# A change to a kernel

A Trainium2 kernel in Tile for eight cores. Each change is traced through the code before it is run; then its result is given, and at the end why.

## The inputs

From the reference program:

~~~python
kernel_name = 'mk_seq_postln_d1_jaxref_r8_02c4b4'
_drawn_inputs = setup_float32
def setup_float32(seed: int=0):
    np.random.seed(seed)
    _w = jnp.asarray
    def _L0_attn_setup():
        import jax, jax.numpy as jnp
        import numpy as np
        DIM = 128
        HEADS = 16
        DIM_HEAD = DIM // HEADS
        LATENT = DIM // 4
        SCALE = DIM_HEAD ** (-0.5)
        key = jax.random.key(0)
        ks = jax.random.split(key, 8)
        B, S = (2, 256)
        init = lambda k, shape, fan_in: jax.random.normal(k, shape, jnp.float32) * fan_in ** (-0.5)
        return {'x': jax.random.normal(ks[0], (B, S, DIM), jnp.float32), 'Wq': init(ks[1], (DIM, DIM), DIM), 'bq': jnp.zeros((DIM,), jnp.float32), 'Wl': init(ks[2], (DIM, LATENT), DIM), 'bl': jnp.zeros((LATENT,), jnp.float32), 'Wk': init(ks[3], (LATENT, DIM), LATENT), 'bk': jnp.zeros((DIM,), jnp.float32), 'Wv': init(ks[4], (LATENT, DIM), LATENT), 'bv': jnp.zeros((DIM,), jnp.float32), 'Wo': init(ks[5], (DIM, DIM), DIM), 'bo': jnp.zeros((DIM,), jnp.float32)}
    _L0_attn_in = _L0_attn_setup()
    def _L0_ffn_setup():
        import jax, jax.numpy as jnp
        import numpy as np
        B, L, H, E, FF, C = (4, 256, 128, 8, 512, 2)
        key = jax.random.key(0)
        ks = jax.random.split(key, 6)
        s = 0.02
        return {'x': jax.random.normal(ks[0], (B, L, H), dtype=jnp.float32), 'Wg': jax.random.normal(ks[1], (H, E), dtype=jnp.float32) * s, 'W1': jax.random.normal(ks[2], (E, H, FF), dtype=jnp.float32) * s, 'b1': jnp.zeros((E, FF), dtype=jnp.float32), 'W2': jax.random.normal(ks[3], (E, FF, H), dtype=jnp.float32) * s, 'b2': jnp.zeros((E, H), dtype=jnp.float32)}
    _L0_ffn_in = _L0_ffn_setup()
    _d = {'L0_attn_x': _L0_attn_in['x'], 'L0_attn_Wq': _L0_attn_in['Wq'], 'L0_attn_bq': _L0_attn_in['bq'], 'L0_attn_Wl': _L0_attn_in['Wl'], 'L0_attn_bl': _L0_attn_in['bl'], 'L0_attn_Wk': _L0_attn_in['Wk'], 'L0_attn_bk': _L0_attn_in['bk'], 'L0_attn_Wv': _L0_attn_in['Wv'], 'L0_attn_bv': _L0_attn_in['bv'], 'L0_attn_Wo': _L0_attn_in['Wo'], 'L0_attn_bo': _L0_attn_in['bo'], 'L0_ffn_Wg': _L0_ffn_in['Wg'], 'L0_ffn_W1': _L0_ffn_in['W1'], 'L0_ffn_b1': _L0_ffn_in['b1'], 'L0_ffn_W2': _L0_ffn_in['W2'], 'L0_ffn_b2': _L0_ffn_in['b2']}
    _x0 = _d['L0_attn_x']
    _d['L0_attn_x'] = jax.random.normal(jax.random.fold_in(jax.random.key(0), 1), (16, 256, 128), dtype=_x0.dtype)
    del _x0
    return _d
def setup_float32(seed=0):
    import zlib
    import numpy as np
    out = dict(_drawn_inputs(seed))
    spreads = {'L0_attn_bq': (0.0, 0.436),
     'L0_attn_bl': (0.0, 0.1),
     'L0_attn_bk': (0.0, 0.8),
     'L0_attn_bv': (0.0, 0.1),
     'L0_attn_bo': (0.0, 0.1),
     'L0_ffn_b1': (0.0, 0.427),
     'L0_ffn_b2': (0.0, 0.1)}
    factors = {}
    for name, (base, spread) in spreads.items():
        noise = np.random.default_rng([zlib.crc32(name.encode()), seed]).standard_normal(out[name].shape)
        drawn = base * np.exp(spread * noise) if base else spread * noise
        out[name] = jnp.asarray(drawn.astype(out[name].dtype))
    for name, factor in factors.items():
        out[name] = (out[name] * factor).astype(out[name].dtype)
    return out
def setup_inputs():
    return {k: jnp.asarray(v).astype(jnp.bfloat16) for k, v in setup_float32(0).items()}
~~~

## The kernel

This version passes the check below. Parts that the changes do not touch are left out, as marked.

~~~python
import numpy as np
import ml_dtypes
import concourse.bass as bass
from concourse import mybir
from concourse.libnrt import CoreAddress, get_dma_mask_from_physical, logical_to_physical_core_id
BF16 = mybir.dt.bfloat16
FP16 = mybir.dt.float16
F32 = mybir.dt.float32
ALU = mybir.AluOpType
ACTF = mybir.ActivationFunctionType
AX = mybir.AxisListType
ET = mybir.EngineType
DIM = 128
NH = 16
DH = 8
LAT = 32
E = 8
FF = 512
K_SEL = 1024
EPS = 1e-5
SCALE = DH ** -0.5
NCAND = 16
SAFE = 72.0
NITER = 6
GROUPS = [list(range(8))]
def input_shard_spec():
    return {"L0_attn_x": (("core_a", "core_b", "hbm"), None, None)}
# ... lines 28 to 44 left out
def kernel(tc, ins, outs):
# ... lines 46 to 52 left out
    NCF = cf_np.shape[1]
    with tc.sbuf_pool(name="w", bufs=1) as wp, tc.sbuf_pool(name="work", bufs=4) as kp, \
            tc.psum_pool(name="small", bufs=1) as smp, tc.manual_schedule(engines={ET.PE, ET.Activation, ET.DVE, ET.Pool, ET.SP}):
        a2a_in = wp.tile([128, 512], F32, name="a2a_in")
        a2a_out = wp.tile([128, 512], F32, name="a2a_out")
        tau_all = wp.tile([128, 8, 1], F32, name="tau_all")
        o_mine = [wp.tile([128, 2, 128], BF16, name=f"o_mine{b}") for b in range(2)]
        o_all = [wp.tile([128, 8, 256], BF16, name=f"o_all{b}") for b in range(2)]
        with tc.collective(replica_groups=GROUPS, shared_outs=[a2a_out[:], tau_all[:], o_all[0][:], o_all[1][:]],
                           sems=4) as cc:
            s_a2a, s_tau, *s_out = cc.sems
            x_sb = wp.tile([128, 4, 128], BF16, name="x_sb")
            identt = wp.tile([128, 128], BF16, name="identt")
            ident = identt[:]
            heads = wp.tile([128, 128], BF16, name="heads")
            hm = wp.tile([128, NH], F32, name="hm")
            vmask = wp.tile([128, 4], F32, name="vmask")
            wl = wp.tile([128, 128], BF16, name="wl")
            wq = wp.tile([128, 128], BF16, name="wq")
            wk = wp.tile([128, 128], BF16, name="wk")
            wv = wp.tile([128, 128], BF16, name="wv")
            bl = wp.tile([128, 1], BF16, name="bl")
            bq = wp.tile([128, 1], BF16, name="bq")
            bo = wp.tile([128, 128], BF16, name="bo")
            wo = wp.tile([128, 128], BF16, name="wo")
            cf = wp.tile([128, NCF], F32, name="cf")
            m16 = wp.tile([128, NCAND], FP16, name="m16")
            wg = wp.tile([128, E], BF16, name="wg")
            wg0 = wp.tile([128, E], BF16, name="wg0")
            w1 = wp.tile([128, E, FF], BF16, name="w1")
            w10 = wp.tile([128, E, FF], BF16, name="w10")
            w2 = wp.tile([128, E, 4, 128], BF16, name="w2")
            b2z = wp.tile([128, 4, 128], BF16, name="b2z")
            dum = wp.tile([1, 8], F32, name="dum")
            onesb = wp.tile([128, 128], BF16, name="onesb")
            km = wp.tile([128, 2, 4, 256], BF16, name="km")
# ... lines 89 to 100 left out
            def xload(eng, b):
                eng.dma_start(out=x_sb[:, 2 * b:2 * b + 2, :], in_=x_d[b].rearrange("(p i) d -> p i d", i=2))
# ... lines 103 to 121 left out
            gbh = wp.tile([128, 128], BF16, name="gbh")
            gb = wp.tile([128, 4, E], F32, name="gb")
            mhalf = wp.tile([128, 4], F32, name="mhalf")
            half = wp.tile([128, 1], F32, name="half")
            latT = wp.tile([128, 512], BF16, name="latT")
            vaug = wp.tile([128, 4, NH, DH + 1], BF16, name="vaug")
            ht = wp.tile([128, 4, 128], BF16, name="ht")
# ... lines 129 to 146 left out
            for g in range(2):
                es = slice(4 * g, 4 * g + 4)
                nc.sync.dma_start(out=w1[1:128, es, :], in_=W1[es, 1:128, :].rearrange("e h f -> h e f"))
                nc.sync.dma_start(out=w10[1:128, es, :],
                                  in_=W1[es, 0:1, :].rearrange("e h f -> h e f").broadcast_to([127, 4, FF]))
            for g in range(2):
                es = slice(4 * g, 4 * g + 4)
# ... lines 154 to 156 left out
            xT = wp.tile([128, 512], BF16, name="xT")
            qT = wp.tile([128, 512], BF16, name="qT")
            qm = wp.tile([128, 2, 4, 256], BF16, name="qm")
            h_sb = wp.tile([128, 4, 128], BF16, name="h_sb")
            hT = wp.tile([128, 4, 128], BF16, name="hT")
            def tok(b):
                return slice(b * 256, (b + 1) * 256)
            def warm(n, tag):
                w_ps = smp.tile([128, 128], F32, name="w_ps", tag=tag)
                for _ in range(n):
                    nc.tensor.matmul(w_ps[:], lhsT=onesb[:], rhs=onesb[:], start=True, stop=True)
            def proj_x(b, tag):
                t_ps = smp.tile([128, 256], BF16, name="t_ps", tag=tag)
                for i in range(2):
                    nc.tensor.transpose(t_ps[:, i * 128:(i + 1) * 128], x_sb[:, 2 * b + i, :], ident)
                nc.vector.tensor_copy(xT[:, tok(b)], t_ps[:])
            def proj_lat(b, tag):
                lat_ps = smp.tile([128, 256], F32, name="lat_ps", tag=tag)
                nc.tensor.matmul(lat_ps[:], lhsT=wl[:], rhs=xT[:, tok(b)], start=True, stop=True)
                nc.vector.tensor_scalar(latT[:, tok(b)], lat_ps[:], bl[:], None, op0=ALU.add)
            def mul_q(b, dst):
                nc.tensor.matmul(dst, lhsT=wq[:], rhs=xT[:, tok(b)], start=True, stop=True)
            def proj_q(b, dst, eng):
                if eng is nc.scalar:
                    nc.scalar.activation(qT[:, tok(b)], dst, ACTF.Identity, bias=bq[:])
                else:
                    nc.vector.tensor_scalar(qT[:, tok(b)], dst, bq[:], None, op0=ALU.add)
            def proj_k(b, dst):
                nc.tensor.matmul(dst, lhsT=wk[:], rhs=latT[:, tok(b)], start=True, stop=True)
            def rows_k(b, src, r, eng):
                rows = slice(32 * r, 32 * r + 32)
                if eng is nc.scalar:
                    nc.scalar.copy(km[rows, b, r, :], src[rows, :])
                else:
                    nc.vector.tensor_copy(km[rows, b, r, :], src[rows, :])
            def mask_q(b, v):
                nc.vector.tensor_scalar(qm[:, b, v, :], qT[:, tok(b)], vmask[:, v:v + 1], None, op0=ALU.mult)
            def proj_v(b, tag):
                v_ps = smp.tile([128, 2, 128], F32, name="v_ps", tag=tag)
                for i in range(2):
                    t = 2 * b + i
                    nc.tensor.matmul(v_ps[:, i, :], lhsT=latT[:, t * 128:(t + 1) * 128], rhs=wv[:],
                                     start=True, stop=True)
                nc.vector.tensor_copy(vaug[:, 2 * b:2 * b + 2, :, 0:DH],
                                      v_ps[:].rearrange("p t (h d) -> p t h d", h=NH))
            UNITS = [(b, jb, rp, vp) for b in range(2) for rp in range(2) for vp in range(2) for jb in range(2)]
            s_tiles, p_tiles, pvs = {}, {}, {}
            def scores(g):
                b, jb, rp, vp = UNITS[g]
                s_ps = bigp.tile([128, 2, 2, 256], F32, name="s_ps", tag="bg")
                s_tiles[g] = s_ps
                for ri in range(2):
                    nc.tensor.matmul(s_ps[:, ri], lhsT=km[:, b, 2 * rp + ri, jb * 128:(jb + 1) * 128],
                                     rhs=qm[:, b, 2 * vp:2 * vp + 2, :], start=True, stop=True)
            def expo(g):
                pt = kp.tile([128, 2, 2, 256], BF16, name="pt")
                p_tiles[g] = pt
                nc.scalar.activation(pt[:], s_tiles.pop(g)[:], ACTF.Exp, scale=SCALE)
            def pvmul(g):
# ... lines 216 to 218 left out
                if first:
                    pvs[b] = smp.tile([128, 2, NH, DH + 1], F32, name="pv", tag="B" if b == 0 else "A")
                pv, pt = pvs[b], p_tiles.pop(g)
                for ri in range(2):
                    for vi in range(2):
                        h = 4 * (2 * rp + ri) + 2 * vp + vi
                        for ib in range(2):
                            nc.tensor.matmul(pv[:, ib, h, :], lhsT=pt[:, ri, vi, ib * 128:(ib + 1) * 128],
                                             rhs=vaug[:, blk, h, :], start=first, stop=(jb == 1),
                                             skip_group_check=True)
                            first = False
            ats, ys, mvs, rss, bnd_ps = {}, {}, {}, {}, {}
            at_all = wp.tile([128, 2, 2, 128], BF16, name="at_all")
            def att_norm(b, rp, n=1):
                pv, H2 = pvs[b], n * NH // 2
                hs = slice(rp * NH // 2, rp * NH // 2 + H2)
                rec = kp.tile([128, 2, H2], F32, name="rec")
                nc.vector.reciprocal(rec[:], pv[:, :, hs, DH])
                nc.vector.tensor_tensor(at_all[:, b].rearrange("p i (h d) -> p i h d", h=NH)[:, :, hs, :],
                                        pv[:, :, hs, 0:DH],
                                        rec[:].unsqueeze(3).broadcast_to([128, 2, H2, DH]), op=ALU.mult)
            def att_res(b, tag):
                yx = smp.tile([128, 260], F32, name="y_ps", tag=tag)
                bnd_ps[b] = yx
                y_ps = yx[:, 0:256].rearrange("p (i d) -> p i d", i=2)
                ys[b] = y_ps
                for i in range(2):
                    nc.tensor.matmul(y_ps[:, i, :], lhsT=ident, rhs=x_sb[:, 2 * b + i, :], start=(i == 0), stop=False,
                                     skip_group_check=True)
                    nc.tensor.matmul(y_ps[:, i, :], lhsT=onesb[:], rhs=bo[:], start=False, stop=False,
                                     skip_group_check=True)
            def att_T(b, tag):
                aT_ps = smp.tile([128, 2, 128], BF16, name="aT_ps", tag=tag)
                for i in range(2):
                    nc.tensor.transpose(aT_ps[:, i, :], at_all[:, b, i, :], ident)
                aT = kp.tile([128, 2, 128], BF16, name="aT")
                nc.vector.tensor_copy(aT[:], aT_ps[:])
                ats[b] = aT
            def att_out(b):
                aT = ats.pop(b)
                for i in range(2):
                    nc.tensor.matmul(ys[b][:, i, :], lhsT=aT[:, i, :], rhs=wo[:], start=False, stop=True,
                                     skip_group_check=True)
            def ln_stats(src, key):
                st = kp.tile([128, 2, 6], F32, name="st")
                mv = kp.tile([128, 2, 2], F32, name="mv")
                for i in range(2):
                    nc.vector.bn_stats(st[:, i, :], src[:, i, :])
                for i in range(2):
                    nc.vector.bn_aggr(mv[:, i, :], st[:, i, :])
                ve = kp.tile([128, 2], F32, name="ve")
                nc.vector.tensor_scalar(ve[:], mv[:, :, 1], EPS, None, op0=ALU.add)
                rs = kp.tile([128, 2], F32, name="rs")
                nc.gpsimd.tensor_tensor(rs[:], ve[:], mhalf[:, 0:2], op=ALU.pow)
                mvs[key], rss[key] = mv, rs
            def att_ht(b):
                for i in range(2):
                    nc.vector.tensor_scalar(ht[:, 2 * b + i, 1:128], ys[b][:, i, 1:128], mvs[b][:, i, 0:1],
                                            rss[b][:, i:i + 1], op0=ALU.subtract, op1=ALU.mult)
            def att_h(b):
                for i in range(2):
                    nc.vector.tensor_scalar(h_sb[:, 2 * b + i, :], ys[b][:, i, :], mvs[b][:, i, 0:1],
                                            rss[b][:, i:i + 1], op0=ALU.subtract, op1=ALU.mult)
            def ht_T(b, tag):
                hT_ps = smp.tile([128, 2, 128], BF16, name="hT_ps", tag=tag)
                for i in range(2):
                    nc.tensor.transpose(hT_ps[:, i, :], ht[:, 2 * b + i, :], ident)
                nc.vector.tensor_copy(hT[:, 2 * b:2 * b + 2, :], hT_ps[:])
            hTf = hT[:].rearrange("p t k -> p (t k)")
            def logits(b, tag):
                l_ps = smp.tile([128, 256], F32, name="l_ps", tag=tag)
                nc.tensor.matmul(l_ps[:], lhsT=wgr[:].rearrange("p e c -> p (e c)"), rhs=hTf[:, tok(b)],
                                 start=True, stop=True)
                nc.vector.tensor_copy(a2a_in[:, tok(b)], l_ps[:])
            lt = wp.tile([128, 4, E], F32, name="lt")
            lts = {}
            def logits_T(t):
                if t == 0:
                    lts[0] = smp.tile([128, 4, E], F32, name="lt_ps", tag="A")
                nc.tensor.matmul(lts[0][:, t, :], lhsT=a2a_in[:, t * 128:(t + 1) * 128],
                                 rhs=identf.rearrange("p (e c) -> p e c", c=NCAND)[:, :, 0],
                                 start=True, stop=True)
                if t == 3:
                    nc.vector.tensor_copy(lt[:], lts[0][:])
            wgp = wp.tile([128, E], BF16, name="wgp")
            wgr = wp.tile([128, E, NCAND], BF16, name="wgr")
            w1p = wp.tile([128, E, FF], BF16, name="w1p")
            sq = wp.tile([128, E], BF16, name="sq")
            bnd2 = wp.tile([128, 1], F32, name="bnd2")
            bnd = wp.tile([128, 1], F32, name="bnd")
            off = wp.tile([128, 1 + NITER], F32, name="off")
            stp = wp.tile([128, NITER, NCAND + 1], F32, name="stp")
            def prep_gate():
                nc.vector.tensor_sub(wgp[:], wg[:], wg0[:])
                nc.vector.tensor_copy(wgr[:], wgp[:].unsqueeze(2).broadcast_to([128, E, NCAND]))
                nc.vector.tensor_mul(sq[:], wg[:], wg[:])
            def prep_norm(tag):
                nrm_ps = smp.tile([128, E], F32, name="nrm_ps", tag=tag)
                nc.tensor.matmul(nrm_ps[:], lhsT=onesb[:], rhs=sq[:], start=True, stop=True)
                nc.vector.tensor_reduce(bnd2[:], nrm_ps[:], axis=AX.X, op=ALU.max)
                nc.vector.tensor_scalar(bnd2[:], bnd2[:], 128.0 * 1.05, 1e-12, op0=ALU.mult, op1=ALU.add)
                nc.gpsimd.tensor_tensor(bnd[:], bnd2[:], half[:], op=ALU.pow)
            def prep_steps():
                nc.vector.tensor_scalar(off[:], cf[:, C0:C1], bnd[:], None, op0=ALU.mult)
                nc.vector.tensor_scalar(stp[:, :, 0:NCAND], cf[:, C1:C2].rearrange("p (i c) -> p i c", c=NCAND),
                                        bnd[:], None, op0=ALU.mult)
            def prep_w1(e):
                nc.gpsimd.tensor_sub(w1p[:, e, :], w1[:, e, :], w10[:, e, :])
            FU = [(b, e) for b in range(2) for e in range(E)]
            u_tiles, h_tiles, y2s = {}, {}, {}
            ysb = wp.tile([128, E, 4, 128], BF16, name="ysb")
            def ffn1(f, half_):
                b, e = FU[f]
                if half_ == 0:
                    u_tiles[f] = fp.tile([128, 4, 256], F32, name="u_ps", tag="u")
                for c in (2 * half_, 2 * half_ + 1):
                    nc.tensor.matmul(u_tiles[f][:, c, :], lhsT=w1p[:, e, c * 128:(c + 1) * 128], rhs=hTf[:, tok(b)],
                                     start=True, stop=True)
            def gelu(f):
                hid = kp.tile([128, 4, 256], BF16, name="hid")
                h_tiles[f] = hid
                nc.scalar.activation(hid[:], u_tiles.pop(f)[:], ACTF.Gelu)
            def ffn2(f, i):
                b, e = FU[f]
                if i == 0:
                    y2s[f] = fp.tile([128, 2, 128], F32, name="y2", tag="y2")
                hid = h_tiles[f]
                for c in range(4):
                    nc.tensor.matmul(y2s[f][:, i, :], lhsT=hid[:, c, i * 128:(i + 1) * 128], rhs=w2[:, e, c, :],
                                     start=(c == 0), stop=(c == 3))
            def ffn_ev(f):
                b, e = FU[f]
                y2 = y2s.pop(f)
                if f in GATED:
                    for i in range(2):
                        nc.scalar.activation(ysb[:, e, 2 * b + i, :], y2[:, i, :], ACTF.Copy,
                                             scale=gb[:, 2 * b + i, e:e + 1])
                elif f % 4 == 3:
                    nc.scalar.copy(ysb[:, e, 2 * b:2 * b + 2, :], y2[:])
                else:
                    nc.vector.tensor_copy(ysb[:, e, 2 * b:2 * b + 2, :], y2[:])
            cmp = wp.tile([128, 512], FP16, name="cmp")
            srch = {}
            def search_init():
                n_ps = smp.tile([128, NCAND + 1], F32, name="n_ps", tag="B")
                nc.vector.memset(n_ps[:, NCAND:NCAND + 1], 1e9)
                srch["n"] = n_ps
                srch["cand"] = off[:, 0:1]
            def search_count(it):
                cnt = kp.tile([128, 1], FP16, name="cnt")
                with nc.allow_low_precision(reason="counts up to 512 are exact in fp16"):
                    nc.vector.tensor_scalar(cmp[:], a2a_out[:], srch["cand"], 0.0, op0=ALU.is_ge, op1=ALU.add,
                                            accum_out=cnt[:])
                srch["cnt"] = cnt
                nc.vector.tensor_add(stp[:, it, NCAND:NCAND + 1], srch["cand"], off[:, it + 1:it + 2])
            def search_sum(it):
                nc.tensor.matmul(srch["n"][:, 0:NCAND], lhsT=srch["cnt"][:].broadcast_to([128, 128]), rhs=m16[:],
                                 start=True, stop=True)
            def search_update(it):
                ge = kp.tile([128, NCAND + 1], F32, name="ge")
                cand = kp.tile([128, 1], F32, name="cand")
                nc.vector.scalar_tensor_tensor(ge[:], srch["n"][:], float(K_SEL) - 0.5, stp[:, it, :],
                                               op0=ALU.is_ge, op1=ALU.mult, accum_out=cand[:])
                srch["cand"] = cand[:]
            def search_send():
                inc = cc.remote_dma_broadcast_einops(tau_all[:], srch["cand"], remote_sem=s_tau,
                                                     repeat="R p f -> S p R f")
                cc.wait_inc(s_tau, inc, acquire=[tau_all[:]])
            sg = wp.tile([128, 4, E], F32, name="sg")
            gT = wp.tile([128, 128], BF16, name="gT")
            zs = {}
            def gate_sig():
                nc.scalar.activation(sg[:], lt[:], ACTF.Tanh, scale=0.5)
                nc.vector.tensor_scalar(sg[:], sg[:], 0.5, 0.5, op0=ALU.mult, op1=ALU.add)
            def gates():
                gm = wp.tile([128, 4, E], F32, name="gm")
                nc.vector.tensor_tensor(gm[:], lt[:], tau_all[:].rearrange("p r f -> p (r f)").unsqueeze(1).broadcast_to([128, 4, E]), op=ALU.is_ge)
                nc.vector.tensor_tensor(gb[:], gm[:], sg[:], op=ALU.mult)
                nc.gpsimd.tensor_copy(gbh[:, 0:32].rearrange("p (t e) -> p t e", e=E), gb[:])
            def gates_T():
                gT_ps = smp.tile([128, 128], BF16, name="gT_ps", tag="A")
                nc.tensor.transpose(gT_ps[:], gbh[:], ident)
                nc.vector.tensor_copy(gT[:], gT_ps[:])
            dgs = {}
            def diag(t, e, eng):
                dg = dgp.tile([128, 128], BF16, name="dg", tag=f"dg{t}_{e}")
                dgs[t, e] = dg
                if eng == "v":
                    nc.vector.tensor_scalar(dg[:], ident, gb[:, t, e:e + 1], None, op0=ALU.mult)
                elif eng == "p":
                    nc.gpsimd.tensor_scalar(dg[:], ident, gb[:, t, e:e + 1], 1.0, op0=ALU.mult, op1=ALU.mult)
                else:
                    nc.scalar.activation(dg[:], ident, ACTF.Copy, scale=gb[:, t, e:e + 1])
            def comb_start(b, tag):
                z_ps = smp.tile([128, 2, 128], F32, name="z_ps", tag=tag)
                zs[b] = z_ps
                for i in range(2):
                    t = 2 * b + i
                    nc.tensor.matmul(z_ps[:, i, :], lhsT=ident, rhs=h_sb[:, t, :], start=(i == 0), stop=False,
                                     skip_group_check=True)
                    nc.tensor.matmul(z_ps[:, i, :], lhsT=gT[:], rhs=b2z[:, t, :], start=False, stop=False,
                                     skip_group_check=True)
            def comb(b, i, e, last):
                t = 2 * b + i
                lhsT = ident if 8 * b + e in GATED else dgs[t, e][:]
                nc.tensor.matmul(zs[b][:, i, :], lhsT=lhsT, rhs=ysb[:, e, t, :], start=False, stop=last,
                                 skip_group_check=True)
            nbs = {}
            def final_bias(b):
                nm = kp.tile([128, 2], F32, name="nm")
                nc.vector.tensor_scalar(nm[:], mvs[2 + b][:, :, 0], -1.0, None, op0=ALU.mult)
                nb = kp.tile([128, 2], F32, name="nb")
                nc.gpsimd.tensor_tensor(nb[:], nm[:], rss[2 + b][:], op=ALU.mult)
                nbs[b] = nb
            def final(b, i, on_act):
                z, mv, rs = zs[b], mvs[2 + b], rss[2 + b]
                if on_act:
                    nc.scalar.activation(o_mine[b][:, i, :], z[:, i, :], ACTF.Identity, scale=rs[:, i:i + 1],
                                         bias=nbs[b][:, i:i + 1])
                else:
                    nc.vector.tensor_scalar(o_mine[b][:, i, :], z[:, i, :], mv[:, i, 0:1], rs[:, i:i + 1],
                                            op0=ALU.subtract, op1=ALU.mult)
            def phys(arm, r):
                return logical_to_physical_core_id(arm.logical - arm.logical % 8 + r, arm.node_id_4)
            def deliver():
                ov = out[:, :, :].rearrange("(r b) (p i) d -> b p r (i d)", r=8, b=2, i=2)
                for arm in tc.SwitchCoreId([ET.Pool, ET.SP, ET.Activation], n=512):
                    me = arm.logical % 8
                    if me == 0:
                        for b in range(2):
                            nc.scalar.dma_start(out=ov[b][:, 0], in_=o_mine[b][:].rearrange("p t h -> p (t h)"))
                        for b in range(2):
                            inc = sum(get_dma_mask_from_physical(phys(arm, r), phys(arm, 0)).bit_count()
                                      for r in range(1, 8))
                            cc.wait_inc(s_out[b], inc, acquire=[o_all[b][:]])
                            nc.sync.dma_start(out=ov[b][:, 1:5], in_=o_all[b][:, 1:5])
                            nc.scalar.dma_start(out=ov[b][:, 5:8], in_=o_all[b][:, 5:8])
# ... lines 456 to 461 left out
            mk = wp.tile([128, 2], F32, name="mk")
            flag = wp.tile([1, 1], mybir.dt.int32, name="flag")
            def k_max(b, src):
                nc.vector.tensor_reduce(mk[:, b:b + 1], src, axis=AX.X, op=ALU.max, apply_absolute_value=True)
            prod = wp.tile([128, 1], BF16, name="prod")
            overs = wp.tile([128, 1], BF16, name="overs")
            def bound_prod():
                mq = wp.tile([128, 1], F32, name="mq")
                nc.vector.tensor_reduce(mq[:], qT[:], axis=AX.X, op=ALU.max, apply_absolute_value=True)
                nc.vector.scalar_tensor_tensor(prod[:], mk[:, 0:1], mk[:, 1:2], mq[:], op0=ALU.max, op1=ALU.mult)
            def bound_heads():
                hs = bnd_ps[0][:, 256:257]
                nc.tensor.matmul(hs, lhsT=heads[:], rhs=prod[:], start=False, stop=True, skip_group_check=True)
                nc.vector.tensor_scalar(overs[:], hs, SAFE / SCALE, None, op0=ALU.is_gt)
            def bound_flag():
                n_over = bnd_ps[0][0:1, 258:259]
                nc.tensor.matmul(n_over, lhsT=overs[:], rhs=onesb[:, 0:1], start=False, stop=True,
                                 skip_group_check=True)
                nc.vector.tensor_copy(flag[:], n_over)
            def attention_max():
                with tc.For_i(0, 2, 1) as b, tc.For_i(0, 2, 1) as i, tc.For_i(0, 4, 1) as r:
                    s_ps = bigp.tile([128, 4, 256], F32, name="sx_ps", tag="bg")
                    for v in range(4):
                        nc.tensor.matmul(s_ps[:, v, :],
                                         lhsT=qm[:].rearrange("p b v t -> p (b v t)")[
                                             :, bass.ds(b * 1024 + i * 128 + v * 256, 128)],
                                         rhs=km[:].rearrange("p b r t -> p (b r t)")[
                                             :, bass.ds(b * 1024 + r * 256, 256)], start=True, stop=True)
                    nm = xp.tile([128, 4], F32, name="nm")
                    nc.vector.tensor_reduce(nm[:], s_ps[:], axis=AX.X, op=ALU.max)
                    nc.vector.tensor_scalar(nm[:], nm[:], -SCALE, None, op0=ALU.mult)
                    px = xp.tile([128, 4, 256], BF16, name="px")
                    for v in range(4):
                        nc.scalar.activation(px[:, v, :], s_ps[:, v, :], ACTF.Exp, scale=SCALE, bias=nm[:, v:v + 1])
                    t_ps = bigp.tile([128, 8, 128], BF16, name="tx_ps", tag="bg")
                    for k in range(8):
                        nc.tensor.transpose(t_ps[:, k, :], px[:, k // 2, (k % 2) * 128:(k % 2 + 1) * 128], ident)
                    pT = xp.tile([128, 8, 128], BF16, name="pT")
                    nc.vector.tensor_copy(pT[:], t_ps[:])
                    o_ps = bigp.tile([128, 4, DH + 1], F32, name="ox_ps", tag="bg")
                    D1 = DH + 1
                    for k in range(8):
                        nc.tensor.matmul(o_ps[:, k // 2, :], lhsT=pT[:, k, :],
                                         rhs=vaug[:].rearrange("p t h d -> p (t h d)")[
                                             :, bass.ds(b * (2 * NH * D1) + r * (4 * D1)
                                                        + ((k % 2) * NH + k // 2) * D1, D1)],
                                         start=(k % 2 == 0), stop=(k % 2 == 1))
                    nc.vector.tensor_copy(
                        pvs[1][:].rearrange("p i h d -> p (i h d)")[
                            :, bass.ds(i * (NH * D1) + r * (4 * D1), 4 * D1)].rearrange("p (h d) -> p h d", d=D1),
                        o_ps[:])
                    rx = xp.tile([128, 4], F32, name="rx")
                    nc.vector.reciprocal(rx[:], o_ps[:, :, DH])
                    nc.vector.tensor_tensor(
                        at_all[:].rearrange("p b i f -> p (b i f)")[
                            :, bass.ds(b * 256 + i * 128 + r * 32, 32)].rearrange("p (h d) -> p h d", d=DH),
                        o_ps[:, :, 0:DH], rx[:].unsqueeze(2).broadcast_to([128, 4, DH]), op=ALU.mult)
            with tc.psum_pool(name="big", bufs=3) as bigp:
                warm(16, "B")
                proj_x(0, "A")
                q0 = bigp.tile([128, 256], F32, name="q0", tag="bg")
                k0 = bigp.tile([128, 256], F32, name="k0", tag="bg")
                warm(4, "B")
                proj_lat(0, "A")
                nc.vector.tensor_reduce(vmask[:], hm[:].rearrange("p (r v) -> p v r", v=4), axis=AX.X, op=ALU.add)
                mul_q(0, q0[:])
                proj_q(0, q0[:], nc.scalar)
                warm(4, "B")
                proj_k(0, k0[:])
                rows_k(0, k0, 0, nc.scalar)
                rows_k(0, k0, 1, nc.scalar)
                mask_q(0, 0)
                mask_q(0, 1)
                warm(7, "B")
                scores(0)
                scores(1)
# ... lines 538 to 545 left out
                def side(g):
                    if g == 0:
                        proj_lat(1, "A")
                    elif g == 1:
                        t = smp.tile([128, 2, 256], F32, name="qk1", tag="A")
# ... lines 551 to 556 left out
                        for r in range(2):
                            rows_k(1, t[:, 1, :], r, nc.vector)
                    elif g == 2:
                        for r in range(2, 4):
                            rows_k(1, qk1["k"], r, nc.vector)
# ... lines 562 to 564 left out
                    elif g == 5:
                        proj_v(1, "A")
                        bound_prod()
                        prep_gate()
                    elif g == 6:
                        prep_norm("A")
                        prep_w1(0)
                        prep_w1(1)
                    elif g == 7:
                        att_norm(0, 0, 2)
                    elif g == 8:
                        prep_steps()
                    elif g == 9:
                        att_T(0, "B")
                    elif g == 10:
                        att_res(0, "B")
                        att_out(0)
                        bound_heads()
                        ln_stats(ys[0], 0)
                        prep_w1(2)
                        prep_w1(3)
                        prep_w1(4)
                    elif g == 11:
                        bound_flag()
                        att_norm(1, 0)
                    elif g == 12:
                        att_ht(0)
                        att_h(0)
                    elif g == 14:
                        ht_T(0, "B")
                for g in range(16):
                    expo(g)
                    if g + 2 < 16:
# ... lines 598 to 602 left out
                with tc.sbuf_pool(name="xp", bufs=2) as xp:
                    with tc.If(over != 0, preferred_fallthrough_block=False):
                        attention_max()
                        att_T(0, "B")
                        att_res(0, "B")
                        att_out(0)
                        ln_stats(ys[0], 0)
                        att_ht(0)
                        att_h(0)
                        ht_T(0, "B")
            with tc.psum_pool(name="ffn", bufs=2, reuse_waits="tile") as fp, tc.sbuf_pool(name="dgp", bufs=1) as dgp:
                nc.scalar.activation(dum[:], dum[:], ACTF.Gelu)
                GATED = {14, 15}
                ev = []
                def at(t, fn, *a):
                    ev.append((t, len(ev), fn, a))
                T0, TF = 2.3, 1.06
                at(-1, att_norm, 1, 1)
                at(-1, att_res, 1, "B")
                at(1.9, logits, 0, "A")
                at(0.3, ffn1, 0, 0)
                at(0.45, ffn1, 0, 1)
                at(0.2, att_T, 1, "A")
                at(1.3, ffn1, 1, 0)
                at(1.65, att_out, 1)
                at(1.85, ffn1, 1, 1)
                at(2.0, ln_stats, ys, 1)
                at(3.5, att_ht, 1)
                at(4.25, ht_T, 1, "A")
                at(6.0, att_h, 1)
                at(4.7, logits, 1, "A")
                def send_logits():
                    inc = cc.remote_dma_broadcast_einops(a2a_out[:], a2a_in[:], remote_sem=s_a2a,
                                                         rearrange="R (S c) f -> S (R c) f")
                    cc.wait_inc(s_a2a, inc, acquire=[a2a_out[:]])
                at(5.9, send_logits)
                at(2.1, prep_w1, 5)
                at(2.2, prep_w1, 6)
                at(2.3, prep_w1, 7)
                for t in range(4):
                    at(9.0 + 1.6 * t, logits_T, t)
                at(6.1, search_init)
                at(14.2, gate_sig)
                TS, TI = 7.4, 1.47
                for it in range(NITER):
                    at(TS + TI * it, search_count, it)
                    at(TS + TI * it + .74, search_sum, it)
                    at(TS + TI * it + 1.15, search_update, it)
                TE = TS + TI * NITER
                at(TE, search_send)
                TG = TE + 1.9
                at(TG, gates)
                for f in range(16):
                    base = T0 + TF * f
                    at(base - 1.0, gelu, f)
                    if f + 2 < 16:
                        at(base, ffn1, f + 2, 0)
                        at(base + .26, ffn1, f + 2, 1)
                    at(base + .53, ffn2, f, 0)
                    at(base + .79, ffn2, f, 1)
                    at(base + 1.25, ffn_ev, f)
                def diags(b, e0, e1, engs):
                    k = 0
                    for e in range(e0, e1):
                        if 8 * b + e in GATED:
                            continue
                        for i in range(2):
                            diag(2 * b + i, e, engs[k % len(engs)])
                            k += 1
                def combine(b, e0, e1):
                    for e in range(e0, e1):
                        for i in range(2):
                            comb(b, i, e, e == E - 1)
                at(TG + .5, diags, 0, 0, 2, "vpvv")
                at(TG + 1.2, gates_T)
                at(TG + 1.21, diags, 0, 2, 8, "pvpvvpvvpvpv")
                at(TG + 1.4, comb_start, 0, "A")
                at(TG + 1.5, combine, 0, 0, 8)
                at(TG + 1.6, diags, 1, 0, 6, "avvpvvavvpva")
                at(TG + 2.0, ln_stats, zs, 0)
                at(TG + 2.05, final_bias, 0)
                at(TG + 2.1, comb_start, 1, "B")
                at(TG + 2.5, combine, 1, 0, 6)
                at(TG + 2.6, combine, 1, 6, 8)
                at(TG + 2.7, ln_stats, zs, 1)
                at(TG + 2.75, final_bias, 1)
                at(TG + 2.8, final, 0, 0, True)
                at(TG + 2.8, final, 0, 1, True)
                at(TG + 3, final, 1, 0, False)
                at(TG + 3, final, 1, 1, True)
                ev.sort(key=lambda q: (q[0], q[1]))
                for _, _, fn, a in ev:
                    if fn is ln_stats:
                        a = (a[0][a[1]], a[1] + (2 if a[0] is zs else 0))
                    fn(*a)
                deliver()
~~~

## The check

Each version is built for the chip and then run in the instruction-level simulator with its race detector on. The run must end, and the outputs must be finite and agree with the reference within bounds. A version can fail by a data race, a semaphore race, a deadlock, NaN or inf, wrong values, a read of memory that it has not written, or a refusal by the build. The simulator fills memory that was never written with NaN and refuses most reads of bytes that still belong to an earlier tile. Tile gives a tile its slot at its first write; tiles of one tag take their slots in the order in which the code first writes them, while other ready work may be reordered; a deadlock over slots is found when the kernel is built.

## Change 1, to the kernel above

~~~diff
--- before.py
+++ after.py
@@ -59,8 +59,8 @@
         o_mine = [wp.tile([128, 2, 128], BF16, name=f"o_mine{b}") for b in range(2)]
         o_all = [wp.tile([128, 8, 256], BF16, name=f"o_all{b}") for b in range(2)]
         with tc.collective(replica_groups=GROUPS, shared_outs=[a2a_out[:], tau_all[:], o_all[0][:], o_all[1][:]],
-                           sems=4) as cc:
-            s_a2a, s_tau, *s_out = cc.sems
+                           sems=5) as cc:
+            s_tau, s_a2a, s_out = cc.sems[0], cc.sems[1:3], cc.sems[3:5]
             x_sb = wp.tile([128, 4, 128], BF16, name="x_sb")
             identt = wp.tile([128, 128], BF16, name="identt")
             ident = identt[:]
@@ -161,8 +161,11 @@
             hT = wp.tile([128, 4, 128], BF16, name="hT")
             def tok(b):
                 return slice(b * 256, (b + 1) * 256)
+            pools = {}
+            def ps_pool(tag):
+                return pools.get(tag, smp)
             def warm(n, tag):
-                w_ps = smp.tile([128, 128], F32, name="w_ps", tag=tag)
+                w_ps = ps_pool(tag).tile([128, 128], F32, name="w_ps", tag=tag)
                 for _ in range(n):
                     nc.tensor.matmul(w_ps[:], lhsT=onesb[:], rhs=onesb[:], start=True, stop=True)
             def proj_x(b, tag):
@@ -238,7 +241,7 @@
                                         pv[:, :, hs, 0:DH],
                                         rec[:].unsqueeze(3).broadcast_to([128, 2, H2, DH]), op=ALU.mult)
             def att_res(b, tag):
-                yx = smp.tile([128, 260], F32, name="y_ps", tag=tag)
+                yx = ps_pool(tag).tile([128, 272], F32, name="y_ps", tag=tag)
                 bnd_ps[b] = yx
                 y_ps = yx[:, 0:256].rearrange("p (i d) -> p i d", i=2)
                 ys[b] = y_ps
@@ -248,7 +251,7 @@
                     nc.tensor.matmul(y_ps[:, i, :], lhsT=onesb[:], rhs=bo[:], start=False, stop=False,
                                      skip_group_check=True)
             def att_T(b, tag):
-                aT_ps = smp.tile([128, 2, 128], BF16, name="aT_ps", tag=tag)
+                aT_ps = ps_pool(tag).tile([128, 2, 128], BF16, name="aT_ps", tag=tag)
                 for i in range(2):
                     nc.tensor.transpose(aT_ps[:, i, :], at_all[:, b, i, :], ident)
                 aT = kp.tile([128, 2, 128], BF16, name="aT")
@@ -280,13 +283,13 @@
                     nc.vector.tensor_scalar(h_sb[:, 2 * b + i, :], ys[b][:, i, :], mvs[b][:, i, 0:1],
                                             rss[b][:, i:i + 1], op0=ALU.subtract, op1=ALU.mult)
             def ht_T(b, tag):
-                hT_ps = smp.tile([128, 2, 128], BF16, name="hT_ps", tag=tag)
+                hT_ps = ps_pool(tag).tile([128, 2, 128], BF16, name="hT_ps", tag=tag)
                 for i in range(2):
                     nc.tensor.transpose(hT_ps[:, i, :], ht[:, 2 * b + i, :], ident)
                 nc.vector.tensor_copy(hT[:, 2 * b:2 * b + 2, :], hT_ps[:])
             hTf = hT[:].rearrange("p t k -> p (t k)")
             def logits(b, tag):
-                l_ps = smp.tile([128, 256], F32, name="l_ps", tag=tag)
+                l_ps = ps_pool(tag).tile([128, 256], F32, name="l_ps", tag=tag)
                 nc.tensor.matmul(l_ps[:], lhsT=wgr[:].rearrange("p e c -> p (e c)"), rhs=hTf[:, tok(b)],
                                  start=True, stop=True)
                 nc.vector.tensor_copy(a2a_in[:, tok(b)], l_ps[:])
@@ -312,10 +315,10 @@
                 nc.vector.tensor_sub(wgp[:], wg[:], wg0[:])
                 nc.vector.tensor_copy(wgr[:], wgp[:].unsqueeze(2).broadcast_to([128, E, NCAND]))
                 nc.vector.tensor_mul(sq[:], wg[:], wg[:])
-            def prep_norm(tag):
-                nrm_ps = smp.tile([128, E], F32, name="nrm_ps", tag=tag)
-                nc.tensor.matmul(nrm_ps[:], lhsT=onesb[:], rhs=sq[:], start=True, stop=True)
-                nc.vector.tensor_reduce(bnd2[:], nrm_ps[:], axis=AX.X, op=ALU.max)
+            def prep_norm():
+                nrm = bnd_ps[0][:, 264:264 + E]
+                nc.tensor.matmul(nrm, lhsT=onesb[:], rhs=sq[:], start=False, stop=True, skip_group_check=True)
+                nc.vector.tensor_reduce(bnd2[:], nrm, axis=AX.X, op=ALU.max)
                 nc.vector.tensor_scalar(bnd2[:], bnd2[:], 128.0 * 1.05, 1e-12, op0=ALU.mult, op1=ALU.add)
                 nc.gpsimd.tensor_tensor(bnd[:], bnd2[:], half[:], op=ALU.pow)
             def prep_steps():
@@ -359,11 +362,23 @@
                     nc.vector.tensor_copy(ysb[:, e, 2 * b:2 * b + 2, :], y2[:])
             cmp = wp.tile([128, 512], FP16, name="cmp")
             srch = {}
+            def send_logits(b):
+                inc = cc.remote_dma_broadcast_einops(a2a_out[:, tok(b)], a2a_in[:, tok(b)], remote_sem=s_a2a[b],
+                                                     rearrange="R (S c) f -> S (R c) f")
+                cc.wait_inc(s_a2a[b], inc, acquire=[a2a_out[:, tok(b)]])
             def search_init():
                 n_ps = smp.tile([128, NCAND + 1], F32, name="n_ps", tag="B")
                 nc.vector.memset(n_ps[:, NCAND:NCAND + 1], 1e9)
                 srch["n"] = n_ps
                 srch["cand"] = off[:, 0:1]
+            def search_first(b):
+                if b == 0:
+                    srch["cnt2"] = kp.tile([128, 2], FP16, name="cnt2")
+                with nc.allow_low_precision(reason="counts up to 512 are exact in fp16"):
+                    nc.vector.tensor_scalar(cmp[:, tok(b)], a2a_out[:, tok(b)], srch["cand"], 0.0, op0=ALU.is_ge,
+                                            op1=ALU.add, accum_out=srch["cnt2"][:, b:b + 1])
+                if b == 0:
+                    nc.vector.tensor_add(stp[:, 0, NCAND:NCAND + 1], srch["cand"], off[:, 1:2])
             def search_count(it):
                 cnt = kp.tile([128, 1], FP16, name="cnt")
                 with nc.allow_low_precision(reason="counts up to 512 are exact in fp16"):
@@ -372,8 +387,10 @@
                 srch["cnt"] = cnt
                 nc.vector.tensor_add(stp[:, it, NCAND:NCAND + 1], srch["cand"], off[:, it + 1:it + 2])
             def search_sum(it):
-                nc.tensor.matmul(srch["n"][:, 0:NCAND], lhsT=srch["cnt"][:].broadcast_to([128, 128]), rhs=m16[:],
-                                 start=True, stop=True)
+                parts = [srch["cnt2"][:, 0:1], srch["cnt2"][:, 1:2]] if it == 0 else [srch["cnt"][:]]
+                for k, c in enumerate(parts):
+                    nc.tensor.matmul(srch["n"][:, 0:NCAND], lhsT=c.broadcast_to([128, 128]), rhs=m16[:],
+                                     start=(k == 0), stop=(k == len(parts) - 1))
             def search_update(it):
                 ge = kp.tile([128, NCAND + 1], F32, name="ge")
                 cand = kp.tile([128, 1], F32, name="cand")
@@ -517,6 +534,7 @@
                             :, bass.ds(b * 256 + i * 128 + r * 32, 32)].rearrange("p (h d) -> p h d", d=DH),
                         o_ps[:, :, 0:DH], rx[:].unsqueeze(2).broadcast_to([128, 4, DH]), op=ALU.mult)
             with tc.psum_pool(name="big", bufs=3) as bigp:
+                pools["bg"] = bigp
                 warm(16, "B")
                 proj_x(0, "A")
                 q0 = bigp.tile([128, 256], F32, name="q0", tag="bg")
@@ -565,33 +583,38 @@
                     elif g == 5:
                         proj_v(1, "A")
                         bound_prod()
-                        prep_gate()
-                    elif g == 6:
-                        prep_norm("A")
                         prep_w1(0)
                         prep_w1(1)
+                        prep_w1(2)
+                    elif g == 6:
+                        prep_gate()
                     elif g == 7:
                         att_norm(0, 0, 2)
                     elif g == 8:
-                        prep_steps()
+                        att_T(0, "B")
                     elif g == 9:
-                        att_T(0, "B")
-                    elif g == 10:
                         att_res(0, "B")
                         att_out(0)
                         bound_heads()
                         ln_stats(ys[0], 0)
-                        prep_w1(2)
+                    elif g == 10:
+                        prep_norm()
+                        bound_flag()
                         prep_w1(3)
-                        prep_w1(4)
                     elif g == 11:
-                        bound_flag()
                         att_norm(1, 0)
-                    elif g == 12:
                         att_ht(0)
                         att_h(0)
+                        prep_steps()
+                        prep_w1(4)
+                    elif g == 13:
+                        ht_T(0, "B")
+                        warm(14, "bg")
                     elif g == 14:
-                        ht_T(0, "B")
+                        logits(0, "bg")
+                    elif g == 15:
+                        att_res(1, "B")
+                        warm(10, "bg")
                 for g in range(16):
                     expo(g)
                     if g + 2 < 16:
@@ -603,49 +626,48 @@
                 with tc.sbuf_pool(name="xp", bufs=2) as xp:
                     with tc.If(over != 0, preferred_fallthrough_block=False):
                         attention_max()
-                        att_T(0, "B")
-                        att_res(0, "B")
+                        att_T(0, "bg")
+                        att_res(0, "bg")
                         att_out(0)
                         ln_stats(ys[0], 0)
                         att_ht(0)
                         att_h(0)
-                        ht_T(0, "B")
+                        ht_T(0, "bg")
+                        logits(0, "bg")
             with tc.psum_pool(name="ffn", bufs=2, reuse_waits="tile") as fp, tc.sbuf_pool(name="dgp", bufs=1) as dgp:
                 nc.scalar.activation(dum[:], dum[:], ACTF.Gelu)
                 GATED = {14, 15}
                 ev = []
                 def at(t, fn, *a):
                     ev.append((t, len(ev), fn, a))
-                T0, TF = 2.3, 1.06
+                T0, TF = 2.65, 1.05
                 at(-1, att_norm, 1, 1)
-                at(-1, att_res, 1, "B")
-                at(1.9, logits, 0, "A")
-                at(0.3, ffn1, 0, 0)
-                at(0.45, ffn1, 0, 1)
-                at(0.2, att_T, 1, "A")
-                at(1.3, ffn1, 1, 0)
-                at(1.65, att_out, 1)
-                at(1.85, ffn1, 1, 1)
+                at(-1, send_logits, 0)
+                at(0.9, ffn1, 0, 0)
+                at(1.1, ffn1, 0, 1)
+                at(1.3, att_T, 1, "A")
+                at(1.45, ffn1, 1, 0)
+                at(1.65, ffn1, 1, 1)
+                at(1.9, att_out, 1)
                 at(2.0, ln_stats, ys, 1)
-                at(3.5, att_ht, 1)
-                at(4.25, ht_T, 1, "A")
-                at(6.0, att_h, 1)
-                at(4.7, logits, 1, "A")
-                def send_logits():
-                    inc = cc.remote_dma_broadcast_einops(a2a_out[:], a2a_in[:], remote_sem=s_a2a,
-                                                         rearrange="R (S c) f -> S (R c) f")
-                    cc.wait_inc(s_a2a, inc, acquire=[a2a_out[:]])
-                at(5.9, send_logits)
+                at(2.1, search_init)
+                at(2.15, search_first, 0)
+                at(3.8, att_ht, 1)
+                at(4.6, ht_T, 1, "A")
+                at(5.2, logits, 1, "A")
+                at(5.8, att_h, 1)
+                at(5.9, send_logits, 1)
                 at(2.1, prep_w1, 5)
                 at(2.2, prep_w1, 6)
                 at(2.3, prep_w1, 7)
                 for t in range(4):
-                    at(9.0 + 1.6 * t, logits_T, t)
-                at(6.1, search_init)
+                    at(7.6 + 1.5 * t, logits_T, t)
                 at(14.2, gate_sig)
-                TS, TI = 7.4, 1.47
+                TS, TI = 7.0, 1.45
+                at(TS, search_first, 1)
                 for it in range(NITER):
-                    at(TS + TI * it, search_count, it)
+                    if it:
+                        at(TS + TI * it, search_count, it)
                     at(TS + TI * it + .74, search_sum, it)
                     at(TS + TI * it + 1.15, search_update, it)
                 TE = TS + TI * NITER
@@ -660,7 +682,7 @@
                         at(base + .26, ffn1, f + 2, 1)
                     at(base + .53, ffn2, f, 0)
                     at(base + .79, ffn2, f, 1)
-                    at(base + 1.25, ffn_ev, f)
+                    at(base + 1.1, ffn_ev, f)
                 def diags(b, e0, e1, engs):
                     k = 0
                     for e in range(e0, e1):
@@ -673,23 +695,26 @@
                     for e in range(e0, e1):
                         for i in range(2):
                             comb(b, i, e, e == E - 1)
-                at(TG + .5, diags, 0, 0, 2, "vpvv")
-                at(TG + 1.2, gates_T)
-                at(TG + 1.21, diags, 0, 2, 8, "pvpvvpvvpvpv")
-                at(TG + 1.4, comb_start, 0, "A")
-                at(TG + 1.5, combine, 0, 0, 8)
-                at(TG + 1.6, diags, 1, 0, 6, "avvpvvavvpva")
-                at(TG + 2.0, ln_stats, zs, 0)
-                at(TG + 2.05, final_bias, 0)
-                at(TG + 2.1, comb_start, 1, "B")
-                at(TG + 2.5, combine, 1, 0, 6)
-                at(TG + 2.6, combine, 1, 6, 8)
-                at(TG + 2.7, ln_stats, zs, 1)
-                at(TG + 2.75, final_bias, 1)
-                at(TG + 2.8, final, 0, 0, True)
-                at(TG + 2.8, final, 0, 1, True)
-                at(TG + 3, final, 1, 0, False)
-                at(TG + 3, final, 1, 1, True)
+                TY = T0 + TF * 16
+                at(TG + .4, gates_T)
+                at(TG + .3, diags, 0, 0, 1, "v")
+                at(TG + .41, diags, 0, 1, 8, "vpv")
+                at(TG + .5, comb_start, 0, "A")
+                for e in range(8):
+                    at(TG + .9 + .3 * e, combine, 0, e, e + 1)
+                TC = TG + 3.1
+                at(TG + 2.4, diags, 1, 0, 6, "vpvavavpva")
+                at(TC, ln_stats, zs, 0)
+                at(TC, final_bias, 0)
+                at(TC, comb_start, 1, "B")
+                for e in range(8):
+                    at(TC + .05 + .05 * e, combine, 1, e, e + 1)
+                at(TC + 1.5, final, 0, 0, True)
+                at(TC + 1.5, final, 0, 1, True)
+                at(TC + 1.2, ln_stats, zs, 1)
+                at(TC + 1.3, final_bias, 1)
+                at(TC + 2.3, final, 1, 0, False)
+                at(TC + 2.3, final, 1, 1, True)
                 ev.sort(key=lambda q: (q[0], q[1]))
                 for _, _, fn, a in ev:
                     if fn is ln_stats:
~~~

### Trace

1. The diff, in order.
- Semaphores: `sems=5`; `s_tau` is one, `s_a2a` and `s_out` are pairs.
- `ps_pool(tag)` picks `bigp` for "bg" and `smp` otherwise; `warm`, `att_res`, `att_T`, `ht_T` and `logits` use it. `y_ps` grows from 260 to 272 columns.
- `prep_norm` writes `bnd_ps[0][:, 264:272]` instead of its own tile.
- `send_logits(b)` and `search_first(b)` work on column halves; `search_sum(0)` adds two matmuls.
- The `side` steps move: `logits(0, "bg")` at g 14, `att_res(1, "B")` at g 15, warms on "bg". The fallback block uses "bg".
- The FFN time list: `search_init` goes from 6.1 to 2.1, `att_h(1)` from 6.0 to 5.8; other times, combine and final move.

2. Semaphores. Each half has its own: `s_a2a[b]` gets one broadcast and one `cc.wait_inc`, and `s_out[b]` still serves `deliver`. Can one half's arrival meet the other's wait? The counters differ, so no. `acquire=[a2a_out[:, tok(b)]]` covers columns 0:256 and 256:512; `search_first(b)` reads only its half, and `search_count(1)` comes after both. The pattern "R (S c) f -> S (R c) f" keeps 128 rows and 256 columns.

3. The shared bank in `prep_norm`. 272 fp32 columns are 1088 bytes, inside a 2048-byte bank. With `start=False`, do old written-bits add stale data at 264:272? `att_res(0)` opens with `start=(i == 0)`, and the Trainium skill's PSUM page says that such a first matmul clears the bits over the whole 2 KiB bank for the quadrants written, here all four. Columns 256, 258 and 264:272 stay clear until their own single matmul, so each overwrites. `prep_norm` runs at g 10, after `att_res(0)` at g 9 set `bnd_ps[0]`; `sq` comes from g 6.

4. Order in `side`. `bound_prod` at g 5 precedes `bound_heads` at g 9; `prep_norm` at g 10 precedes `prep_steps` at g 11; `att_ht(0)` at g 11 precedes `ht_T(0)` at g 13 and `logits(0)` at g 14, whose `wgr` dates from g 6. Tag B runs pv0, aT_ps, y_ps(0), hT_ps, y_ps(1), and each tile's last printed reader precedes the next first write: `att_norm(0,0,2)` at g 7, aT copy at g 8, `att_h(0)` at g 11, hT copy at g 13. Tag A passes from `v_ps` at g 5 to pv1. The `pvmul` placement is partly left out, and nothing here depends on moving it.

5. Tag "bg", three slots of 4 KiB, so two banks each: six, plus A and B makes eight. Can the warms stall? At g 13 units 13, 14 and 15 are the live scores. `expo(13)` is already emitted, so `w_ps` can take that slot; `logits(0)` follows `expo(14)`, the last warm follows `expo(15)`. Activation needs only scores emitted earlier on TensorE, so no cycle. In the fallback, aT_ps, y_ps, hT_ps and l_ps make four tiles, and aT_ps is copied out before the fourth. That closes. The fallback replaces `ys[0]` only, so `ys[1]` stays in tag B.

6. Split first count. `cnt2` columns 0 and 1 are written at 2.15 and 7.0, and `search_sum(0)` at 7.74 reads both; k=0 starts the group, k=1 stops it, total equals one 512-column count. `stp[:, 0, NCAND]` is written with b = 0. `srch["cand"]` comes from `search_init` at 2.1, which is before 2.15 in the sorted list.

7. Tag B in the FFN phase. `search_init` allocates `n_ps` with `tag="B"` in `smp`, where `bufs=1`, and its first write is `nc.vector.memset(n_ps[:, NCAND:NCAND + 1], 1e9)`. Who holds B at that moment? y_ps(1), written at g 15. Its accesses in the list are `att_out(1)` at 1.9 (TensorE), `ln_stats(ys, 1)` at 2.0, `att_ht(1)` at 3.8 and `att_h(1)` at 5.8, the last three on VectorE. In the old list `att_h(1)` stood at 6.0 and `search_init` at 6.1, so the tile was finished. Now the memset stands at 2.1, ahead of two readers.

8. Can the memset overtake safely? The slot is freed only after every access to y_ps(1), including the `tensor_scalar` calls of `att_ht(1)` and `att_h(1)`. These are on VectorE, the memset's own engine. `tc.manual_schedule(engines={ET.PE, ET.Activation, ET.DVE, ET.Pool, ET.SP})` names VectorE, so its stream follows the written order: memset, `search_first(0)`, ..., `att_ht(1)`, ..., `att_h(1)`. The Trainium skill's PSUM page gives VectorE a strict FIFO queue, so later reads do not pass a waiting memset. The memset waits for `att_h(1)`, and `att_h(1)` waits behind the memset. Is there a second slot or a different bank? `n_ps` calls `smp.tile` directly, and tag B has one slot. Were the scheduler free to put the memset later, the cycle would vanish, since `search_first` uses only `srch["cand"]`; the manual schedule speaks against that.

9. Rest of the list. `gelu(0)` at 1.65 follows `ffn1(0)` at 0.9 and 1.1. TG is 7.0 + 8.7 + 1.9 = 17.6; the gated `ffn_ev(14)` is at 2.65 + 14.7 + 1.1 = 18.45, after `gates`. `ffn_ev(15)` at 19.5 precedes `combine(1, 7)` at TC + 0.4 = 21.1. `comb_start(0, "A")` follows `gates_T`; `comb_start(1, "B")` at 20.7 follows the last `search_update`. Diagonals precede their combines.

10. Weighing. Semaphores, written-bits, "bg" slots and the split count close. Step 7 leaves one cycle on VectorE over the single slot of tag B, met on every run, independent of data or timing. It should be reported when the kernel is built, as a deadlock over slots. The remaining doubt is whether the memset could be moved behind `att_h(1)`. The forecast is a deadlock.

Verdict before the run: it deadlocks (chance of passing: 15 in 100).

### Result

The version deadlocked.

~~~text
concourse.bass_interp.DeadlockException: Deadlock detected!
Tile n_ps_771 (needed by I-772, InstMemset from kernel.py::371) is waiting for a slot of tag 'B' of pool 'small' (bufs=1); all of that tag's slots are held by y_ps_602.
If the tiles on a line above must be live at the same time, raise bufs= for their tag or give some of them another tag.
Core 0, ins I-775, InstTensorScalarPtr from kernel.py::378 deadlocked waiting for instruction I-772, InstMemset from kernel.py::371 to start in instruction I-775
Core 0, ins I-776, InstTensorTensor from kernel.py::381 deadlocked waiting for instruction I-775, InstTensorScalarPtr from kernel.py::378 to start in instruction I-776
Core 0, ins I-798, InstTensorCopy from kernel.py::362 deadlocked waiting for instruction I-776, InstTensorTensor from kernel.py::381 to start in instruction I-798
Core 0, ins I-801, InstTensorScalarPtr from kernel.py::279 deadlocked waiting for instruction I-798, InstTensorCopy from kernel.py::362 to start in instruction I-801
Core 0, ins I-802, InstTensorScalarPtr from kernel.py::279 deadlocked waiting for instruction I-801, InstTensorScalarPtr from kernel.py::279 to start in instruction I-802
Core 0, ins I-815, InstMatmult from kernel.py::288 deadlocked waiting for instruction I-801, InstTensorScalarPtr from kernel.py::279 to complete in instruction I-815
Core 0, ins I-816, InstMatmult from kernel.py::288 deadlocked waiting for instruction I-802, InstTensorScalarPtr from kernel.py::279 to complete in instruction I-816
Core 0, ins I-816, InstMatmult from kernel.py::288 deadlocked waiting for instruction I-815, InstMatmult from kernel.py::288 to start in instruction I-816
Core 0, ins I-817, InstTensorCopy from kernel.py::289 deadlocked waiting for instruction I-816, InstMatmult from kernel.py::288 to complete in instruction I-817
Core 0, ins I-817, InstTensorCopy from kernel.py::289 deadlocked waiting
~~~

## Trying a fix

Steps 7 and 8 found this: n_ps_771's memset I-772 needs the 'B' slot that y_ps_602 holds until `att_h(1)`, later on VectorE. The memset must follow 5.8, while `search_first(0)` at 2.15 still needs `srch["cand"]`, hence its initial value moves out of `search_init`.

~~~diff
--- before.py
+++ after.py
@@ -362,5 +362,5 @@
                     nc.vector.tensor_copy(ysb[:, e, 2 * b:2 * b + 2, :], y2[:])
             cmp = wp.tile([128, 512], FP16, name="cmp")
-            srch = {}
+            srch = {"cand": off[:, 0:1]}
             def send_logits(b):
                 inc = cc.remote_dma_broadcast_einops(a2a_out[:, tok(b)], a2a_in[:, tok(b)], remote_sem=s_a2a[b],
@@ -371,5 +371,4 @@
                 nc.vector.memset(n_ps[:, NCAND:NCAND + 1], 1e9)
                 srch["n"] = n_ps
-                srch["cand"] = off[:, 0:1]
             def search_first(b):
                 if b == 0:
@@ -651,5 +650,5 @@
                 at(1.9, att_out, 1)
                 at(2.0, ln_stats, ys, 1)
-                at(2.1, search_init)
+                at(6.1, search_init)
                 at(2.15, search_first, 0)
                 at(3.8, att_ht, 1)
~~~

At 6.1 every access to `y_ps` of tile 1 is already emitted, and `n_ps` is first used by `search_sum(0)` at 7.74. `search_first` touches no PSUM, so the early count stays at 2.15 and reads `off` through the dictionary. The new order adds no tile and no space. The remaining risk is a second fault, in the split collective or the shared bank, that the deadlock hid; the trace closes both, so passing is likely. Chance of passing: 86 in 100.

The patched version passed the check.

The pass shows that the deadlock is gone once `search_init`, at 6.1, comes after the holder's last access, with the early first count still at 2.15; the patched version was not run on a chip. The patch cures the fault. Only the early time of `search_init` is given up: `n_ps` is first needed at 7.74. The move of the initial `srch["cand"]` and the move of the memset were not run apart.

## Why change 1 failed

The rule: where a tag has one slot, a tile's first write waits for the last access to the tile that holds the slot, so under a manual schedule no such access may stand behind it on the same engine, or wait for an instruction that does. It comes from the message (one slot, its holder) and from `manual_schedule`, which lists VectorE. Before the change, `att_h(1)` at 6.0 ahead of `search_init` at 6.1 protected these lines.

On a chip. The build stops while the instructions are being ordered, so no program exists and nothing reaches a chip.

The trace in hindsight. The forecast was right, by the right cause. Steps 7 and 8 decided it and hold: step 7 named the holder of tag B, and step 8 closed the cycle through VectorE's written order.

The result settles step 8's doubt whether the memset could be placed after `att_h(1)`: it kept its written place. The closings of steps 2, 3 and 6 on semaphores, written-bits and the split count fit the patched version, which passed and keeps those semaphores, matmuls and counts. Step 4 noted that the placement of `pvmul` is partly left out and did not rest on it.

To carry over. When a change moves the first write of a tile whose tag has one slot under a manual schedule, list every access to the tile now holding that slot and check that none comes later on the same engine, and that none on another engine waits for an instruction behind that first write. Check also what else the moved function sets, here `srch["cand"]`.
